# A change to a kernel

A Trainium2 kernel in raw Bass. Each change is traced through the code before it is run; then its result is given, and at the end why.

## The inputs

The reference program's inputs, by name, type and shape:

~~~text
x: float32 [4, 256, 256]
ctx_512: float32 [4, 256, 64]
mask_SxS2_bk1: bool [256, 256]
mask_BxS2_bf0: bool [4, 256]
g_xattn: float32 [2]
g_ffn: float32 [2]
L0_xattn_Wq: float32 [64, 64]
L0_xattn_Wk: float32 [64, 64]
L0_xattn_gamma_raw: float32 []
L0_ffn_gate_up_proj: float32 [4, 256, 512]
L0_ffn_down_proj: float32 [4, 256, 256]
L1_xattn_Wq: float32 [64, 64]
L1_xattn_bq: float32 [64]
L1_xattn_Wk: float32 [64, 64]
L1_xattn_bk: float32 [64]
L1_ffn_gate_w: float32 [256, 64]
L1_ffn_w_gate: float32 [64, 256, 96]
L1_ffn_w_up: float32 [64, 256, 96]
L1_ffn_w_down: float32 [64, 96, 256]
~~~

## The kernel

This version passes the check below. Parts that the changes do not touch are left out, as marked.

~~~python
from contextlib import ExitStack
import concourse.bass as bass
from concourse import mybir
F32 = mybir.dt.float32
U8 = mybir.dt.uint8
BF16 = mybir.dt.bfloat16
F16 = mybir.dt.float16
I32 = mybir.dt.int32
U32 = mybir.dt.uint32
ALU = mybir.AluOpType
ACT = mybir.ActivationFunctionType
P = 128
EPS = 1e-5
TOP_K_RATIO = 0.3
HEADS0 = 4
TOP_K_EXPERTS = 8
MASKED = -1e35
FLOOR = -1e30
REMOVED = -3e38
N_BANKS = 8
# ... lines 21 to 27 stand in the diff
OVER_AFTER = 36
LIST_AT = 13
PAIR_FACTOR = 1821
PAIR_SHIFT = 14
SUM_FROM = 88
def gated_layers_kernel(nc, x, ctx_in, mask_ss, mask_bs, g_xattn, g_ffn, wq0, wk0, gamma_raw, gate_up, down,
                        wq1, bq1, wk1, bk1, router_w, w_gate_up, w_down, out):
    B, S, D = x.shape
    C = ctx_in.shape[2]
    NT = B * S // P
    HB = S // P
    NE0, _, GU = gate_up.shape
    I0 = GU // 2
    KC = D // P
    IC = I0 // P
    T = B * S
    NE, I1 = 2 * w_down.shape[0], w_down.shape[1]
# ... lines 45 to 48 left out
    SIM_SCALE = 1.0 / (float(C // HEADS0) ** 0.5 * HEADS0)
    SCORE_SCALE = float(C) ** -0.5
    x_f = x.rearrange("b s d -> (b s) d").rearrange("(t p) d -> p t d", p=P)
    out_f = out.rearrange("b s d -> (b s) d").rearrange("(t p) d -> p t d", p=P)
    ctx_f = ctx_in.rearrange("b s d -> (b s) d").rearrange("(t p) d -> p t d", p=P)
    NR = PHASES * NE
    REGION = -(-(T // PHASES) // CAP) * CAP
    NP = NE // 2
    PAIRS = PHASES * NP
    UNITS = 2 * PAIRS
    HT = NT // PHASES
    MAX_OVER = T * TOP_K_EXPERTS // CAP + 1
    def pair_of_experts(p):
        return NP - 1 - p if p < NP else p - NP
# ... lines 63 to 76 stand in the diff
        def sem(name):
            return stack.enter_context(nc.semaphore(name))
        ident = sb("ident", [P, P])
        xs = sb("xs", [P, NT, D])
        ctx_rows = sb("ctx_rows", [P, NT, C])
        ctx_t = sb("ctx_t", [C, T])
        w_rows = sb("w_rows", [C, 4, C])
        w_t = sb("w_t", [C, 4, C])
        bias1 = sb("bias1", [C, 2])
        proj_rows = sb("proj_t", [P, 4, T])
        proj_t = proj_rows[0:C]
        sim = sb("sim", [P, NT, S])
        work = sb("work", [P, NT, S])
        top8 = sb("top8", [P, NT, ROUNDS, 8])
        adj = sb("adj", [P, NT, S])
        scores = sb("scores", [P, NT, S])
        x3 = scores
        mask_s8 = sb("mask_s8", [P, HB, S], U8)
        mask_b8 = sb("mask_b8", [P, B, S], U8)
        pen_s = sb("pen_s", [P, HB, S])
        pen_b = sb("pen_b", [P, B, S])
        pen = sb("pen", [P, NT, S])
# ... lines 99 to 111 left out
        base = sb("base", [P, NT, D])
        xn = sb("xn", [P, NT, D])
# ... lines 114 to 119 left out
        y0_t = sb("y0_t", [P, KC, T])
# ... lines 121 to 129 left out
        l_top = sb("l_top", [P, NT, TOP_K_EXPERTS])
# ... lines 131 to 137 left out
        before = sb("before", [P, P], BF16)
# ... lines 139 to 143 left out
        place8 = sb("place8", [P, NT, TOP_K_EXPERTS])
        place_at = sb("place_at", [P, NT, TOP_K_EXPERTS], U32)
        x_rows = sb("x_rows", [P, NT, D])
        empty_rows = sb("empty_rows", [P, 2 * D])
        pick_w = sb("pick_w", [P, NT, TOP_K_EXPERTS])
# ... lines 149 to 153 left out
        region_id = sb("region_id", [P, NR])
        over_y_row = sb("over_y_row", [P, NR])
        pick_over = sb("pick_over", [P, NT, TOP_K_EXPERTS])
        pick_pair = sb("pick_pair", [P, NT, TOP_K_EXPERTS])
        pick_slot = sb("pick_slot", [P, NT, TOP_K_EXPERTS])
        pick_int = sb("pick_int", [P, NT, TOP_K_EXPERTS], I32)
        gather_at = sb("gather_at", [P, NT, TOP_K_EXPERTS], U32)
        over_of = sb("over_of", [P, 8])
        over_of_i = sb("over_of_i", [P, 2], I32)
        over_diag = sb("over_diag", [P, 3, P])
        over_list = sb("over_list", [1, 3, P], I32)
        over_total = sb("over_total", [1, 4], I32)
# ... lines 166 to 180 stand in the diff
        x_slots = [x_home[0:CAP, n * 2 * D:(n + 1) * 2 * D].rearrange("p (h d) -> p h d", h=2) for n in range(X_RING)]
        y_home = down_w[:].rearrange("p e i d -> p (e i d)")
        y_slots = [y_home[0:CAP, n * 2 * D:(n + 1) * 2 * D].rearrange("p (h d) -> p h d", h=2) for n in range(Y_RING)]
        x_slots_t = flat(silu0)[:, 0:2 * KC * CAP].rearrange("p (n k c) -> p n k c", n=2, k=KC)
        silu1 = flat(up0)[0:I1, 0:2 * CAP].rearrange("p (n c) -> p n c", n=2)
        h1_t = flat(up0)[0:I1, 2 * CAP:4 * CAP].rearrange("p (n c) -> p n c", n=2)
        picked = h0_t[:].rearrange("p n i t -> p (n i t)").rearrange("p (k n) -> p k n", k=TOP_K_EXPERTS)
        gathered = flat(work).rearrange("p (n d) -> p n d", n=G_RING)
        over_home, cut = flat(xn_t), [0]
        def over_buffer(n):
            cut.append(cut[-1] + n)
            return over_home[:, cut[-2]:cut[-1]]
        over_x_row = over_buffer(D)[0:CAP]
        over_x_t = over_buffer(KC * CAP).rearrange("p (k c) -> p k c", k=KC)
        over_wgu = over_buffer(KC * 2 * I1).rearrange("p (k n) -> p k n", k=KC)
        over_wd = over_buffer(D)[0:I1]
        over_silu, over_h = over_buffer(CAP)[0:I1], over_buffer(CAP)[0:I1]
        over_y = over_buffer(D)[0:CAP]
        picked_part = over_buffer(TOP_K_EXPERTS * NE).rearrange("p (k n) -> p k n", k=TOP_K_EXPERTS)
# ... lines 200 to 202 left out
        bank_filled = sem("bank_filled")
# ... lines 204 to 215 left out
        ebias_ready, exp_ready, dead_ready = sem("ebias_ready"), sem("exp_ready"), sem("dead_ready")
        l_neg_ready, e_ready, rw_ready = sem("l_neg_ready"), sem("e_ready"), sem("rw_ready")
        consts_ready, rows_ready, rows_cleared = sem("consts_ready"), sem("rows_ready"), sem("rows_cleared")
        x3_ready, x_rows_ready = sem("x3_ready"), sem("x_rows_ready")
        chosen_ready, place_ready = sem("chosen_ready"), sem("place_ready")
        placed_a = [sem(f"placed_a{g}") for g in range(TOP_K_EXPERTS // 2)]
        placed_b = [sem(f"placed_b{b}") for b in range(B // 2)]
        x_landed = [sem(f"x_landed{n}") for n in range(X_RING)]
        w_landed = [sem(f"w_landed{n}") for n in range(W_RING)]
        y_landed = [sem(f"y_landed{n}") for n in range(Y_RING)]
        xt_filled, xt_copied, gu_filled = sem("xt_filled"), sem("xt_copied"), sem("gu_filled")
        silu1_ready, h_ready, y_filled, y_ready = sem("silu1_ready"), sem("h_ready"), sem("y_filled"), sem("y_ready")
        over_diag_ready, over_list_filled, over_ready = sem("over_diag_ready"), sem("over_list_filled"), sem("over_ready")
        over_x, over_w, over_landed = sem("over_x"), sem("over_w"), sem("over_landed")
# ... lines 230 to 232 left out
        y_cleared, gather_at_ready, summed = sem("y_cleared"), sem("gather_at_ready"), sem("summed")
# ... lines 234 to 243 left out
        F_SIM[0], F_SIM[1] = add_fill("sim", "dve"), add_fill("sim", "act")
        F_CTX[1] = add_fill("ctx", "act")
        F_PROJ[0, 1], F_PROJ[1, 1] = add_fill("q0", "act"), add_fill("k0", "act")
        F_SIM[2], F_SIM[3] = add_fill("sim", "act"), add_fill("sim", "act")
# ... lines 248 to 250 left out
        for b in range(B):
            F_SCORE[b] = add_fill("score", "act")
        F_ADJT, F_XNT, F_YT, F_XNT2, F_LOGIT = {}, {}, {}, {}, {}
# ... lines 254 to 270 left out
        F_YT[0], F_YT[1] = add_fill("yt", "dve"), add_fill("yt", "dve")
# ... lines 272 to 283 left out
        F_YT[2], F_YT[3] = add_fill("yt", "dve"), add_fill("yt", "dve")
# ... lines 285 to 299 left out
        def tiles_of(b):
            return range(0, NT) if b is None else range(b * HB, (b + 1) * HB)
        def span(b):
            return slice(tiles_of(b).start, tiles_of(b).stop)
        def xn_t_view(k, b, permuted):
            if permuted:
                return xn_t[:, k].rearrange("p (f e b g) -> p f e b g", f=2, e=NE0, b=B // 2)[:, b // 2, :, b % 2, :]
# ... lines 307 to 316 left out
        def load_over_entry(eng, n, j, most):
            return eng.value_load(over_list[0:1, n, bass.ds(j, 1)], min_val=0, max_val=most)
        OVER_XT, OVER_Y, OVER_GU = 6, 6, 7
        def pick_of(n):
            phase, m = n // (HT * TOP_K_EXPERTS), n % (HT * TOP_K_EXPERTS)
            return phase * HT + m % HT, (TOP_K_EXPERTS - 1 - m // HT)
        PICKS = NT * TOP_K_EXPERTS
        block = stack.enter_context(nc.Block())
        @block.sync
        def _(sp):
            sp.dma_start(ctx_rows[:], ctx_f).then_inc(ld["ctx"], 16)
# ... lines 328 to 331 left out
            sp.dma_start(xs[:], x_f).then_inc(ld["x"], 16)
            sp.dma_start(gates[:, 0:2], g_xattn.rearrange("(a n) -> a n", a=1).to_broadcast([P, 2])).then_inc(ld["gates"], 16)
            sp.dma_start(gates[:, 2:4], g_ffn.rearrange("(a n) -> a n", a=1).to_broadcast([P, 2])).then_inc(ld["gates"], 16)
            sp.dma_start(gates[:, 4:5], gamma_raw.to_broadcast([P, 1])).then_inc(ld["gates"], 16)
            sp.dma_start(mask_s8[:], mask_ss.rearrange("(h p) m -> p h m", p=P)).then_inc(ld["ms"], 16)
            sp.dma_start(mask_b8[:].rearrange("p b s -> p (b s)"), mask_bs.rearrange("(a b) s -> a (b s)", a=1).to_broadcast([P, B * S])).then_inc(ld["mb"], 16)
            for e in range(NE0):
                sp.dma_start(gu_w[:, e], gate_up[e].rearrange("(k p) n -> p k n", p=P)).then_inc(ld["gu"], 16)
            for e in range(NE0):
                sp.dma_start(down_w[:, e], down[e].rearrange("(k p) n -> p k n", p=P)).then_inc(ld["down"], 16)
            sp.dma_start(router[:], router_w.rearrange("(k p) n -> p k n", p=P)).then_inc(ld["router"], 16)
            sp.wait_ge(rows_ready, 1)
# ... lines 344 to 351 stand in the diff
                n, e = w_slot(p), pair_of_experts(p)
                if p >= W_RING:
# ... lines 354 to 370 stand in the diff
                sp.dma_start(over_wd, w_down[bass.ds(pair, 1), :, bass.ds(half, 1)].rearrange("a p h d -> p (a h d)")).then_inc(over_w, 16)
            def load_over_rows(first):
                sp.dma_start(over_x_row, rows_dram[bass.ds(first, 2 * CAP)].rearrange("(p h) d -> p h d", h=2)[:, 0]).then_inc(over_x, 16)
            def run_over():
                total_over = load_over(sp)
                with sp.Fori(0, total_over) as j:
                    first_next = load_over_entry(sp, 0, j + 1, NR * REGION)
                    pair_next = load_over_entry(sp, 1, j + 1, NP - 1)
                    half_next = load_over_entry(sp, 2, j + 1, 1)
                    sp.wait_ge(over_xt_filled, j + 1)
                    load_over_rows(first_next)
# ... lines 382 to 417 stand in the diff
                sp.dma_start(out_f[:, t], x3[:, t]).then_inc(stored, 16)
            sp.wait_ge(stored, 16 * NT)
            sp.wait_ge(over_x, total_over * 16 + 16)
            sp.wait_ge(over_w, total_over * 32 + 32)
            sp.sem_inc(over_begun, 1)
        @block.gpsimd
        def _(pool):
            pool.memset(ident[:], 0.0).then_inc(ident_zero, 1)
            pool.wait_ge(ident_zero, 1)
            pool.affine_select(out=ident[:], in_=ident[:], compare_op=ALU.not_equal, fill=1.0, base=0,
                               pattern=[[-1, P]], channel_multiplier=1).then_inc(ident_ready, 1)
            pool.memset(empty_rows[:], 0.0).then_inc(rows_ready, 1)
# ... lines 430 to 433 left out
            pool.iota(row_id[:], [[0, 1]], base=0, channel_multiplier=1, allow_small_or_imprecise_dtypes=True).then_inc(consts_ready, 1)
            pool.memset(twos_b[:], 2.0).then_inc(consts_ready, 1)
            pool.iota(region_id[:], [[1, NR]], base=0, channel_multiplier=0, allow_small_or_imprecise_dtypes=True).then_inc(consts_ready, 1)
            for n in range(PHASES):
                for h in range(2):
                    pool.iota(first_row[:, n].rearrange("p (q h) -> p q h", h=2)[:, :, h], [[2 * REGION, NP]], base=1 + h + n * NE * REGION,
                              channel_multiplier=0, allow_small_or_imprecise_dtypes=True).then_inc(consts_ready, 1)
            pool.wait_ge(consts_ready, 10)
            pool.affine_select(out=before[:], in_=twos_b[:], compare_op=ALU.is_gt, fill=0.0, base=0,
# ... lines 443 to 446 left out
            pool.tensor_scalar(pen_b[:], mask_b8[:], MASKED, None, ALU.mult).then_inc(pen_step, 1)
            pool.wait_ge(pen_step, 3)
            for b in range(B):
                for h in range(HB):
                    pool.tensor_tensor(pen[:, b * HB + h], pen_s[:, h], pen_b[:, b], ALU.add).then_inc(pen_ready, 1)
# ... lines 452 to 457 left out
            def up_times_silu(half, experts):
                for e in experts:
                    q = half * NE0 + e
                    emptied(pool, F_UP[q])
                    if q >= 2:
                        pool.wait_ge(bank_filled, F_DOWN[q - 2] + 1)
# ... lines 464 to 468 left out
            pool.tensor_scalar(a_scale[:], rstd[:, 0], coef[:, 2:3], 1.0, ALU.mult, ALU.add).then_inc(ab_ready, 1)
# ... lines 470 to 480 left out
            def scatter(t, k, placed):
                pool.indirect_dma_start(rows_dram, bass.IndirectOffsetOnAxis(ap=place_at[:, t, k:k + 1], axis=0),
                                        x_rows[:, t, :], None).then_inc(placed, 16)
            def place_first_half(placed_from, placed_to):
                for n in range(placed_from, placed_to):
                    g, t, k = n // (2 * HT), n // 2 % HT, 2 * (n // (2 * HT)) + n % 2
                    if n < 2 * HT and n % (2 * HB) == 0:
                        pool.wait_ge(rows_cleared, 16)
                        pool.wait_ge(place_ready, n // (2 * HB) + 1)
                        pool.wait_ge(x_rows_ready, HB * (n // (2 * HB) + 1))
                    scatter(t, k, placed_a[g])
# ... lines 492 to 499 left out
            place_first_half(13, HT * TOP_K_EXPERTS)
            for b in (2, 3):
                pool.wait_ge(place_ready, b + 1)
                pool.wait_ge(x_rows_ready, HB * (b + 1))
                for t in tiles_of(b):
                    for k in range(TOP_K_EXPERTS):
                        scatter(t, k, placed_b[b - B // 2])
            def gather(n):
# ... lines 508 to 510 left out
                pool.indirect_dma_start(gathered[:, n % G_RING], None, y_dram[0:Y_MAIN + Y_OVER] if t < HT else y_dram,
                                        bass.IndirectOffsetOnAxis(ap=gather_at[:, t, k:k + 1], axis=0)).then_inc(gather_landed[n % G_RING], 16)
# ... lines 513 to 515 left out
            y_stored(NP - 1)
            total_over = load_over(pool)
            pool.wait_ge(over_landed, total_over * 16 + 1)
            pool.sem_inc(over_begun, 1)
            pool.wait_ge(dead_ready, B)
# ... lines 521 to 523 left out
            for n in range(PICKS // 2, PICKS):
                if n % (2 * HT) == 0:
                    y_stored(PAIRS - 4 + (n - PICKS // 2) // (2 * HT))
                gather(n)
        @block.tensor
        def _(pe):
# ... lines 530 to 533 left out
            def transpose_ctx(half):
                begin(F_CTX[half])
                for t in range(NT // 2):
                    last = pe.transpose(bank(F_CTX[half])[0:C, t * P:(t + 1) * P], ctx_rows[:, half * (NT // 2) + t, :], ident[:])
                last.then_inc(bank_filled, 1)
            def project(w, half):
                i = F_PROJ[w, half]
                begin(i)
                pe.matmul(bank(i)[0:C, :], w_t[:, w, :], ctx_t[:, half * HALF:(half + 1) * HALF], start=True, stop=True).then_inc(bank_filled, 1)
            def query_times_key(layer, fill, b):
                begin(fill[b])
                for h in range(HB):
                    t = b * HB + h
                    last = pe.matmul(bank(fill[b])[:, h * S:(h + 1) * S], proj_t[:, 2 * layer, t * P:(t + 1) * P],
                                     proj_t[:, 2 * layer + 1, b * S:(b + 1) * S], start=True, stop=True)
                last.then_inc(bank_filled, 1)
# ... lines 550 to 555 left out
            last.then_inc(bank_filled, 1)
# ... lines 557 to 573 left out
            for b in range(B):
                query_times_key(1, F_SCORE, b)
            def transpose_adj(b):
                i = F_ADJT[b]
                begin(i)
                pe.wait_ge(adj_ready, HB * (b + 1))
                for h in range(HB):
                    for m in range(HB):
                        last = pe.transpose(bank(i)[:, h * S + m * P:h * S + (m + 1) * P],
                                            adj[:, b * HB + m, h * P:(h + 1) * P], ident[:])
                last.then_inc(bank_filled, 1)
            def transpose_normed(fill, rows, ready, b):
                i = fill[b]
                begin(i)
                pe.wait_ge(ready, HB * (b + 1))
                for k in range(KC):
                    for h in range(HB):
                        last = pe.transpose(bank(i)[:, k * S + h * P:k * S + (h + 1) * P],
                                            rows[:, b * HB + h, k * P:(k + 1) * P], ident[:])
                last.then_inc(bank_filled, 1)
            def expert_down0(q):
# ... lines 595 to 601 left out
                last.then_inc(bank_filled, 1)
            def expert_gate_up0(q):
                half, e = q // NE0, q % NE0
                for part, fill in enumerate((F_GATE[q], F_UP[q])):
                    begin(fill)
                    for ic in range(IC):
                        for k in range(KC):
                            c = part * I0 + ic * P
                            last = pe.matmul(bank(fill)[:, ic * TE:(ic + 1) * TE], gu_w[:, e, k, c:c + P],
                                             xn_t[:, k, half * HALF + e * TE:half * HALF + (e + 1) * TE], start=k == 0, stop=k == KC - 1)
                    last.then_inc(bank_filled, 1)
            def transpose_y0(b):
                emptied(pe, F_DOWN[b // 2 * NE0 + NE0 - 1])
                i = F_YT[b]
                begin(i)
                for h in range(HB):
                    for k in range(KC):
                        t = b * HB + h
                        last = pe.transpose(bank(i)[:, h * D + k * P:h * D + (k + 1) * P],
                                            y0_t[:, k, t * P:(t + 1) * P], ident[:])
                last.then_inc(bank_filled, 1)
            def router_logits(b):
# ... lines 624 to 626 left out
                for h in range(HB):
                    t = b * HB + h
# ... lines 629 to 631 left out
                last.then_inc(bank_filled, 1)
            transpose_adj(0)
            transpose_adj(1)
            transpose_normed(F_XNT, xn, xn_ready, 0)
            transpose_normed(F_XNT, xn, xn_ready, 1)
# ... lines 637 to 646 left out
            transpose_normed(F_XNT, xn, xn_ready, 2)
# ... lines 648 to 650 left out
            transpose_normed(F_XNT, xn, xn_ready, 3)
# ... lines 652 to 656 left out
            transpose_normed(F_XNT2, x_rows, x_rows_ready, 0)
            transpose_normed(F_XNT2, x_rows, x_rows_ready, 1)
# ... lines 659 to 664 left out
            def rank_rows(b):
# ... lines 666 to 668 left out
                for h in range(HB):
                    t = b * HB + h
                    at = bank(i)[:, h * NE:(h + 1) * NE]
                    first = t // (NT // PHASES) * (NT // PHASES)
                    for n in range(first, t):
                        pe.matmul(at, twos_b[:], chosen[:, n, :], start=n == first, stop=False)
                    last = pe.matmul(at, before[:], chosen[:, t, :], start=t == first, stop=True)
                last.then_inc(bank_filled, 1)
# ... lines 677 to 681 left out
            transpose_normed(F_XNT2, x_rows, x_rows_ready, 2)
            router_logits(2)
            transpose_normed(F_XNT2, x_rows, x_rows_ready, 3)
# ... lines 685 to 692 left out
            last.then_inc(bank_filled, 1)
            emptied(pe, F_COUNT)
            emptied(pe, F_LOGIT[B - 1])
            def transpose_slots(u):
                p, h = u // 2, u % 2
                if h == 0:
                    pe.wait_ge(x_landed[p % X_RING], 16 * (p // X_RING + 1))
                need(pe, xt_copied, u - 1)
                for k in range(KC):
                    last = pe.transpose(psum[:, h, k * CAP:(k + 1) * CAP], x_slots[p % X_RING][:, h, k * P:(k + 1) * P],
                                        ident[0:CAP, 0:CAP])
                last.then_inc(xt_filled, 1)
            def gate_up1(u):
                p, h = u // 2, u % 2
                pe.wait_ge(xt_copied, u + 1)
                if h == 0:
                    pe.wait_ge(w_landed[w_slot(p)], 32 * w_round(p))
                need(pe, h_ready, u - 1)
                for part in range(2):
                    for k in range(KC):
                        last = pe.matmul(psum[0:I1, 2 + h, part * CAP:(part + 1) * CAP], wgu[w_slot(p)][:, h, k, part * I1:(part + 1) * I1],
                                         x_slots_t[:, h, k, :], start=k == 0, stop=k == KC - 1)
                last.then_inc(gu_filled, 1)
            def down1(u):
# ... lines 717 to 719 left out
                pe.matmul(psum[0:CAP, 4 + h, 0:D], h1_t[:, h], wd[w_slot(p)][:, h], start=True, stop=True).then_inc(y_filled, 1)
# ... lines 721 to 724 left out
            def run_over():
                total_over = load_over(pe)
                with pe.Fori(0, total_over) as j:
                    pe.wait_ge(over_x, j * 16 + 16)
                    pe.wait_ge(over_y_ready, j + 1)
                    pe.sem_inc(over_begun, 1)
                    for k in range(KC):
                        last = pe.transpose(psum[:, OVER_XT, k * CAP:(k + 1) * CAP], over_x_row[:, k * P:(k + 1) * P], ident[0:CAP, 0:CAP])
                    last.then_inc(over_xt_filled, 1)
                    pe.wait_ge(over_xt_copied, j + 1)
                    pe.wait_ge(over_w, j * 32 + 32)
                    pe.sem_inc(over_begun, 1)
                    for part in range(2):
                        for k in range(KC):
                            last = pe.matmul(psum[0:I1, OVER_GU, part * CAP:(part + 1) * CAP], over_wgu[:, k, part * I1:(part + 1) * I1],
                                             over_x_t[:, k, :], start=k == 0, stop=k == KC - 1)
                    last.then_inc(over_gu_filled, 1)
                    pe.wait_ge(over_h_ready, j + 1)
                    pe.sem_inc(over_begun, 1)
                    pe.matmul(psum[0:CAP, OVER_Y, KC * CAP:KC * CAP + D], over_h, over_wd, start=True, stop=True).then_inc(over_y_filled, 1)
            transpose_slots(0)
            transpose_slots(1)
            for u in range(UNITS):
                if u == LIST_AT:
                    list_over()
                if u == 2 * OVER_AFTER:
                    run_over()
# ... lines 752 to 758 left out
        def _(act):
            def filled(i):
                act.wait_ge(bank_filled, i + 1)
# ... lines 762 to 777 left out
            copy_scaled(sim, F_SIM, 1, SIM_SCALE)
# ... lines 779 to 781 left out
            copy_scaled(sim, F_SIM, 2, SIM_SCALE)
            copy_scaled(sim, F_SIM, 3, SIM_SCALE)
# ... lines 784 to 786 left out
            for b in range(B):
                emptied(act, F_SIM[b])
                act.activation(adj[:, span(b)], sim[:, span(b)], ACT.Sigmoid).then_inc(sig_ready, 1)
# ... lines 790 to 793 left out
            for b in range(B):
                copy_scaled(scores, F_SCORE, b, SCORE_SCALE)
            act.wait_ge(ab_ready, 2)
            for t in range(NT):
                act.activation(base[:, t], xs[:, t], ACT.Identity, bias=a_shift[:, t:t + 1], scale=a_scale[:, t:t + 1]).then_inc(base_ready, 1)
            def normalise(n, b):
                act.wait_ge(shift_ready, layernorm_count(n, b))
                for t in tiles_of(b):
                    dst, ready = (x_rows[:, t], x_rows_ready) if n == 3 else (xn[:, t], xn_ready)
                    act.activation(dst, xs[:, t], ACT.Identity, bias=shift[:, n, t:t + 1], scale=rstd[:, n, t:t + 1]).then_inc(ready, 1)
# ... lines 804 to 808 left out
            def evacuate_down(q):
                filled(F_DOWN[q])
                half, e = q // NE0, q % NE0
                for k in range(KC):
                    last = act.copy(y0_t[:, k, half * HALF:(half + 1) * HALF].rearrange("p (n e) -> p e n", e=NE0)[:, e],
# ... lines 814 to 822 left out
            def exp_scores(b):
                for t in tiles_of(b):
                    act.wait_ge(ebias_ready, t + 1)
                    act.activation(work[:, t], work[:, t], ACT.Exp, bias=exp_bias[:, t:t + 1], scale=rstd[:, 2, t:t + 1],
                                   accum_out=row_sum[:, t:t + 1]).then_inc(exp_ready, 1)
            def copy_logits(b):
                filled(F_LOGIT[b])
                act.copy(logits[:, span(b)].rearrange("p h n -> p (h n)"), bank(F_LOGIT[b])[:, 0:HB * NE]).then_inc(evac["act"], 1)
# ... lines 831 to 834 left out
            def finish_x3(b):
                act.wait_ge(dead_ready, b + 1)
                for t in tiles_of(b):
                    act.activation(x3[:, t], xs[:, t], ACT.Identity, bias=dead_nan[:, t:t + 1]).then_inc(x3_ready, 1)
# ... lines 839 to 887 left out
            def silu_gate(u):
                act.wait_ge(gu_filled, u + 1)
                need(act, h_ready, u - 1)
                act.activation(silu1[:, u % 2], psum[0:I1, 2 + u % 2, 0:CAP], ACT.Silu).then_inc(silu1_ready, 1)
# ... lines 892 to 896 left out
                act.copy(y_slots[p % Y_RING][:, h], psum[0:CAP, 4 + h, 0:D]).then_inc(y_ready, 1)
            def run_over():
                total_over = load_over(act)
                act.sem_inc(over_y_ready, 1)
                with act.Fori(0, total_over) as j:
                    act.wait_ge(over_gu_filled, j + 1)
                    act.activation(over_silu, psum[0:I1, OVER_GU, 0:CAP], ACT.Silu).then_inc(over_silu_ready, 1)
                    act.wait_ge(over_y_filled, j + 1)
                    act.wait_ge(over_landed, j * 16 + 1)
                    act.copy(over_y, psum[0:CAP, OVER_Y, KC * CAP:KC * CAP + D]).then_inc(over_y_ready, 1)
            def store_y(p):
# ... lines 908 to 924 stand in the diff
        def _(dve):
            steps = [0]
            def link(ins):
                steps[0] += 1
                ins.then_inc(dve_step, 1)
                dve.wait_ge(dve_step, steps[0])
            def filled(i):
                dve.wait_ge(bank_filled, i + 1)
            def statistics(n, b):
                tiles, both = tiles_of(b), span(b)
                for t in tiles:
                    last = dve.bn_stats(stats[:, t], xs[:, t])
# ... lines 937 to 941 left out
                dve.tensor_scalar(var_eps[:, n, both], mv[:, n, both, 1], EPS, None, ALU.add).then_inc(var_ready, 1)
# ... lines 943 to 947 left out
            dve.tensor_scalar(sim[:, 0:HB, :].rearrange("p h s -> p (h s)"), bank(F_SIM[0]), SIM_SCALE, None,
                              ALU.mult).then_inc(evac["dve"], 1)
            def keep_top(b):
                emptied(dve, F_SIM[b])
                tiles = range(b * HB, (b + 1) * HB)
                for r in range(ROUNDS):
                    for t in tiles:
                        if r:
                            dve.wait_ge(rest_ready, t % HB + 1 + HB * ((ROUNDS - 1) * b + r - 1))
                        dve.max(top8[:, t, r], (work if r else sim)[:, t]).then_inc(top8_ready, 1)
                    if r < ROUNDS - 1:
                        for t in tiles:
                            dve.wait_ge(top8_ready, t % HB + 1 + HB * (ROUNDS * b + r))
                            dve.match_replace(work[:, t], top8[:, t, r], (work if r else sim)[:, t], REMOVED).then_inc(rest_ready, 1)
                dve.wait_ge(top8_ready, HB * ROUNDS * (b + 1))
                dve.wait_ge(sig_ready, b + 1)
                for t in tiles:
                    kth = top8[:, t, (TOPK - 1) // 8, (TOPK - 1) % 8:(TOPK - 1) % 8 + 1]
                    dve.scalar_tensor_tensor(out=adj[:, t], in0=sim[:, t], scalar=kth, in1=adj[:, t], op0=ALU.is_ge,
# ... lines 967 to 974 left out
            def mix_adjacencies(b):
                two = span(b)
                filled(F_ADJT[b])
                dve.tensor_tensor(adj[:, two].rearrange("p h s -> p (h s)"), adj[:, two].rearrange("p h s -> p (h s)"),
                                  bank(F_ADJT[b]), ALU.add).then_inc(evac["dve"], 1)
                emptied(dve, F_ADJT[b])
                dve.wait_ge(base_ready, HB * (b + 1))
                link(dve.scalar_tensor_tensor(out=xs[:, two], in0=adj[:, two], scalar=coef[:, 1:2], in1=base[:, two],
                                              op0=ALU.mult, op1=ALU.add))
            def add_layer0(b):
                filled(F_YT[b])
                dve.scalar_tensor_tensor(out=xs[:, span(b)].rearrange("p h s -> p (h s)"), in0=bank(F_YT[b]),
                                         scalar=tg[:, 2:3], in1=xs[:, span(b)].rearrange("p h s -> p (h s)"),
                                         op0=ALU.mult, op1=ALU.add).then_inc(evac["dve"], 1)
                emptied(dve, F_YT[b])
            def masked_scores(b):
                tiles = tiles_of(b)
                dve.wait_ge(rstd_ready, layernorm_count(2, b))
                for t in tiles:
                    last = dve.scalar_tensor_tensor(out=work[:, t], in0=xs[:, t], scalar=mv[:, 2, t, 0:1], in1=scores[:, t],
                                                    op0=ALU.subtract, op1=ALU.mult)
                link(last)
                for t in tiles:
                    last = dve.tensor_tensor_reduce(out=work[:, t], in0=work[:, t], in1=pen[:, t], scale=1.0, scalar=FLOOR,
                                                    op0=ALU.add, op1=ALU.max, accum_out=row_max[:, t:t + 1])
                link(last)
                for t in tiles:
                    dve.scalar_tensor_tensor(out=exp_bias[:, t:t + 1], in0=row_max[:, t:t + 1], scalar=-1.0,
                                             in1=rstd[:, 2, t:t + 1], op0=ALU.mult, op1=ALU.mult).then_inc(ebias_ready, 1)
            def add_softmax(b):
# ... lines 1005 to 1012 left out
                for t in tiles:
                    last = dve.scalar_tensor_tensor(out=xs[:, t], in0=work[:, t], scalar=inv_sum[:, t:t + 1], in1=xs[:, t],
                                                    op0=ALU.mult, op1=ALU.add)
# ... lines 1016 to 1028 left out
            def place_rows(b):
# ... lines 1030 to 1033 left out
                dve.tensor_tensor(place[:, both], bank(F_RANK[b])[:, 0:HB * NE].rearrange("p (h e) -> p h e", h=HB),
                                  first_row[:, 1 - b // 2].rearrange("p (a e) -> p a e", a=1).to_broadcast([P, HB, NE]), ALU.add).then_inc(evac["dve"], 1)
# ... lines 1036 to 1040 left out
                dve.tensor_scalar(place_at[:, both], place8[:, both], -1.0, None, ALU.add).then_inc(place_ready, 1)
# ... lines 1042 to 1055 left out
            emptied(dve, F_SCORE[B - 1])
# ... lines 1057 to 1078 left out
            dve.tensor_scalar(n_over[:], bank(F_COUNT)[:, 0:NR], 1.0, -1.0, ALU.max, ALU.add).then_inc(evac["dve"], 1)
            emptied(dve, F_COUNT)
            def list_over(step):
# ... lines 1082 to 1085 left out
                elif step == 1:
                    link(dve.tensor_copy(n_over[:], n_over_i[:, 1]))
                    link(dve.tensor_scalar(n_over[:, 0:1], n_over[:, 0:1], 1.0, None, ALU.add))
                elif step == 2:
                    link(dve.tensor_tensor_scan(over_end[:], n_over[:], zeros[:], 0.0, ALU.add, ALU.add))
                elif step == 3:
                    dve.tensor_copy(over_total[0:1, 0:1], over_end[0:1, NR - 1:NR])
                    link(dve.tensor_scalar(list_scratch[:, 0], over_end[:], row_id[:], 0.0, ALU.is_le, ALU.add, accum_out=region))
                elif step == 4:
                    link(dve.scalar_tensor_tensor(out=list_scratch[:, 1], in0=over_end[:], scalar=row_id[:], in1=n_over[:],
                                                  op0=ALU.is_le, op1=ALU.mult, accum_out=chunk))
                    link(dve.tensor_scalar(region, region, float(NR - 1), None, ALU.min))
                elif step == 5:
                    link(dve.tensor_tensor(chunk, row_id[:], chunk, ALU.subtract))
                    link(dve.tensor_scalar(later, region, 0.0, None, ALU.is_gt))
                    link(dve.tensor_tensor(chunk, chunk, later, ALU.add))
# ... lines 1102 to 1106 left out
                elif step == 7:
                    link(dve.tensor_copy(pair, over_of_i[:, 1:2]))
                    link(dve.scalar_tensor_tensor(out=second, in0=pair, scalar=-2.0, in1=region, op0=ALU.mult, op1=ALU.add))
                    link(dve.scalar_tensor_tensor(out=chunk, in0=chunk, scalar=float(2 * CAP), in1=second, op0=ALU.mult, op1=ALU.add))
                elif step == 8:
                    link(dve.scalar_tensor_tensor(out=chunk, in0=pair, scalar=float(2 * REGION), in1=chunk, op0=ALU.mult, op1=ALU.add))
                    link(dve.tensor_scalar(later, pair, float(NP), -float(NP), ALU.is_ge, ALU.mult))
                    link(dve.tensor_tensor(pair, pair, later, ALU.add))
# ... lines 1115 to 1122 left out
                elif step == 10:
                    link(dve.tensor_tensor(over_y_row[:], over_end[:], n_over[:], ALU.subtract))
                    link(dve.tensor_scalar(over_y_row[:], over_y_row[:], float(CAP), -float(CAP), ALU.mult, ALU.add))
                elif step == 11:
                    link(dve.tensor_scalar(over_y_row[:, 0:1], over_y_row[:, 0:1], float(CAP), None, ALU.add))
            def router_weights(b, step):
# ... lines 1129 to 1139 left out
                else:
                    dve.tensor_tensor(rw[:, both], e_val[:, both], e_scale[:, both].rearrange("p (t a) -> p t a", a=1).to_broadcast([P, HB, NE]),
                                      ALU.mult).then_inc(rw_ready, 1)
            def find_picks(t, step):
                def of_picks(row):
                    return row.rearrange("p (a n) -> p a n", a=1).to_broadcast([P, TOP_K_EXPERTS, NE])
                if step == 0:
                    at = place8[:, t].rearrange("p (k a) -> p k a", a=1).to_broadcast([P, TOP_K_EXPERTS, NE])
# ... lines 1148 to 1150 left out
                elif step == 2:
                    link(dve.tensor_reduce(pick_w[:, t], picked_part, mybir.AxisListType.X, ALU.add))
                elif step == 3:
                    link(dve.tensor_tensor(picked_part, picked, of_picks(over_y_row[:, NE:NR] if t < HT else over_y_row[:, 0:NE]), ALU.mult))
                else:
                    link(dve.tensor_reduce(pick_over[:, t], picked_part, mybir.AxisListType.X, ALU.add))
            def find_y_rows(step):
                if step == 0:
                    link(dve.tensor_scalar(pick_int[:], place_at[:].bitcast(I32), 7, None, ALU.arith_shift_right))
                    link(dve.tensor_scalar(pick_int[:], pick_int[:], PAIR_FACTOR, None, ALU.mult))
                elif step == 1:
                    link(dve.tensor_scalar(pick_int[:], pick_int[:], PAIR_SHIFT, None, ALU.arith_shift_right))
                    link(dve.tensor_copy(pick_pair[:], pick_int[:]))
                elif step == 2:
                    link(dve.scalar_tensor_tensor(out=pick_slot[:], in0=pick_pair[:], scalar=-2.0 * REGION, in1=place8[:], op0=ALU.mult, op1=ALU.add))
                    link(dve.tensor_scalar(pick_int[:], pick_slot[:], -1.0, None, ALU.add))
                elif step == 3:
                    link(dve.tensor_scalar(pick_int[:], pick_int[:], 1, None, ALU.arith_shift_right))
# ... lines 1169 to 1178 stand in the diff
                    dve.tensor_tensor(gather_at[:], pick_pair[:], pick_over[:], ALU.add).then_inc(gather_at_ready, 1)
            def add_pick(n):
                t, k = pick_of(n)
                dve.wait_ge(gather_landed[n % G_RING], 16 * (n // G_RING + 1))
                need(dve, summed, n - HT + 1)
                dve.scalar_tensor_tensor(out=x3[:, t], in0=gathered[:, n % G_RING], scalar=pick_w[:, t, k:k + 1], in1=x3[:, t],
                                         op0=ALU.mult, op1=ALU.add).then_inc(summed, 1)
            LIST_FROM = 1
            WEIGHTS_FROM = LIST_FROM + 14
            FIND_FROM = WEIGHTS_FROM + 3 * B
            ROWS_FROM = FIND_FROM + 5 * NT
            dve.wait_ge(h0_ready, 2 * NE0)
            dve.wait_ge(x3_ready, NT)
            def copy_slots_t(u):
                dve.wait_ge(xt_filled, u + 1)
                need(dve, gu_filled, u - 1)
                dve.tensor_copy(x_slots_t[:, u % 2].rearrange("p k n -> p (k n)"), psum[:, u % 2, 0:KC * CAP]).then_inc(xt_copied, 1)
            def up_times_silu1(u):
                dve.wait_ge(silu1_ready, u + 1)
                need(dve, y_filled, u - 1)
                dve.tensor_tensor(h1_t[:, u % 2], silu1[:, u % 2], psum[0:I1, 2 + u % 2, CAP:2 * CAP], ALU.mult).then_inc(h_ready, 1)
            def run_over():
                total_over = load_over(dve)
                with dve.Fori(0, total_over) as j:
                    dve.wait_ge(over_xt_filled, j + 1)
                    dve.tensor_copy(over_x_t.rearrange("p k n -> p (k n)"), psum[:, OVER_XT, 0:KC * CAP]).then_inc(over_xt_copied, 1)
                    dve.wait_ge(over_silu_ready, j + 1)
                    dve.tensor_tensor(over_h, over_silu, psum[0:I1, OVER_GU, CAP:2 * CAP], ALU.mult).then_inc(over_h_ready, 1)
            copy_slots_t(0)
            copy_slots_t(1)
            for u in range(UNITS):
                if u == 2 * OVER_AFTER:
                    run_over()
# ... lines 1212 to 1229 left out
def kernel(**inputs):
# ... lines 1231 to 1236 left out
    for name in _INS:
# ... lines 1238 to 1241 left out
        args.append(nc.dram_tensor(f"in_{name}", a.shape, _mybir.dt.from_np(a.dtype), kind="ExternalInput").ap())
    gate_up = _np.concatenate([_np.asarray(inputs["L1_ffn_w_gate"]), _np.asarray(inputs["L1_ffn_w_up"])], axis=2)
    n_experts, d_model, d_both = gate_up.shape
# ... lines 1245 to 1247 left out
    down = down.reshape(n_experts // 2, 2, down.shape[1], d_model).transpose(0, 2, 1, 3)
    for name, a in (("L1_ffn_w_gate_up", gate_up), ("L1_ffn_w_down", down)):
        a = _np.ascontiguousarray(a)
        arrays[f"in_{name}"] = a
        args.append(nc.dram_tensor(f"in_{name}", a.shape, _mybir.dt.from_np(a.dtype), kind="ExternalInput").ap())
    x = arrays["in_x"]
    out = nc.dram_tensor("out_0", x.shape, _mybir.dt.from_np(x.dtype), kind="ExternalOutput").ap()
# ... lines 1255 to 1257 left out
~~~

## The check

Each version is built for the chip and then run in the instruction-level simulator with its race detector on. The run must end, and the outputs must be finite and agree with the reference within bounds. A version can fail by a data race, a semaphore race, a deadlock, NaN or inf, wrong values, a read of memory that it has not written, or a refusal by the build. The simulator fills memory that was never written with NaN and refuses most reads of bytes that still belong to an earlier tile.

## Change 1, to the kernel above

~~~diff
--- before.py
+++ after.py
@@ -21,7 +21,7 @@
 BANK = 512
 PHASES = 2
 CAP = 96
-W_RING = 16
+W_RING = 21
 X_RING = 8
 Y_RING = 4
 G_RING = 8
@@ -63,14 +63,14 @@
     def pair_row(p):
         return (pair_of_experts(p) + (NP if p < NP else 0)) * 2 * REGION
     def w_slot(p):
-        return p % W_RING if p < NP else W_RING - 1 - (p - NP) % W_RING
+        return (p if p < NP else NP - 1 - pair_of_experts(p)) % W_RING
     def w_round(p):
-        return p // W_RING + 1 if p < NP else NP // W_RING + (p - NP) // W_RING
+        return p // W_RING + 1 if p < NP else len(range(w_slot(p), NP, W_RING)) + (p - NP) // W_RING
     rows_dram = nc.dram_tensor("expert_rows", [NR * REGION + 2 * CAP, D], F32, kind="Internal").ap()
     Y_MAIN, Y_OVER = NP * 2 * CAP, (-(-(T * TOP_K_EXPERTS) // CAP // 2) * 2 + 2) * CAP
     y_dram = nc.dram_tensor("expert_y", [2 * Y_MAIN + Y_OVER, D], F32, kind="Internal").ap()
     def y_row(p):
-        return pair_of_experts(p) * 2 * CAP + (0 if p < NP else Y_MAIN + Y_OVER)
+        return Y_OVER + pair_of_experts(p) * 2 * CAP + (0 if p < NP else Y_MAIN)
     with ExitStack() as stack:
         def sb(name, shape, dt=F32):
             return stack.enter_context(nc.sbuf_tensor(name, shape, dt))
@@ -166,15 +166,17 @@
         def flat(home):
             return home[:].rearrange("p t s -> p (t s)")
         WG, WD = 2 * KC * 2 * I1, 2 * D
-        wgu_own = sb("wgu", [P, 1, 4 * WG])
-        homes = [flat(t) for t in (base, adj, sim, xn, pen, y0_t)]
-        wgu_at = [flat(wgu_own)[:, n * WG:(n + 1) * WG] for n in range(4)]
+        wgu_own = sb("wgu", [P, 1, 7 * WG])
+        wd_own = sb("wd", [P, 1, 3 * WD])
+        homes = [flat(t) for t in (base, adj, sim, xn, pen, y0_t, xs)]
+        wgu_at = [flat(wgu_own)[:, n * WG:(n + 1) * WG] for n in range(7)]
         for home in homes:
             wgu_at += [home[:, n * WG:(n + 1) * WG] for n in range(2)]
-        proj_flat, pen_b_flat = flat(proj_rows), flat(pen_b)
-        wd_at = [proj_flat[0:I1, n * WD:(n + 1) * WD] for n in range(8)]
-        wd_at += [home[0:I1, 2 * WG:2 * WG + WD] for home in homes[0:5]]
-        wd_at += [pen_b_flat[0:I1, 0:WD], homes[5][0:I1, 2 * WG:2 * WG + WD], pen_b_flat[0:I1, WD:2 * WD]]
+        proj_flat, pen_b_flat, wd_flat, ctx_flat = flat(proj_rows), flat(pen_b), flat(wd_own), flat(ctx_rows)
+        in_home = [home[0:I1, 2 * WG:2 * WG + WD] for home in homes]
+        wd_at = [proj_flat[0:I1, n * WD:(n + 1) * WD] for n in range(8)] + [wd_flat[0:I1, n * WD:(n + 1) * WD] for n in range(3)]
+        wd_at += [ctx_flat[0:I1, 0:WD], in_home[0], in_home[1], in_home[2]]
+        wd_at += [in_home[3], in_home[4], pen_b_flat[0:I1, 0:WD], in_home[5], pen_b_flat[0:I1, WD:2 * WD], in_home[6]]
         wgu = [w.rearrange("p (h k n) -> p h k n", h=2, k=KC) for w in wgu_at]
         wd = [w.rearrange("p (h d) -> p h d", h=2) for w in wd_at]
         x_home = gu_w[:].rearrange("p e k n -> p (e k n)")
@@ -344,8 +346,9 @@
             by_pair = rows_dram[0:NR * REGION].rearrange("(e r) d -> e (r d)", e=PAIRS)
             sp.dma_start(by_pair[:, 0:2 * CAP * D].rearrange("e (p n) -> p e n", p=CAP),
                          empty_rows[0:CAP].rearrange("p (a n) -> p a n", a=1).to_broadcast([CAP, PAIRS, 2 * D])).then_inc(rows_cleared, 16)
-            later_y = y_dram[Y_MAIN:].rearrange("(e p h) d -> p e (h d)", p=CAP, h=2)
-            sp.dma_start(later_y, empty_rows[0:CAP].rearrange("p (a n) -> p a n", a=1).to_broadcast(list(later_y.shape))).then_inc(y_cleared, 16)
+            def clear_y(first, last):
+                part = y_dram[first:last].rearrange("(e p h) d -> p e (h d)", p=CAP, h=2)
+                sp.dma_start(part, empty_rows[0:CAP].rearrange("p (a n) -> p a n", a=1).to_broadcast(list(part.shape))).then_inc(y_cleared, 16)
             def load_weights(p):
                 if NP <= p < NP + W_RING:
                     return
@@ -354,17 +357,11 @@
                     sp.wait_ge(y_filled, 2 * (p - W_RING) + 2)
                 sp.dma_start(wgu[n].rearrange("p h k n -> p (h k n)"), w_gate_up[e].rearrange("p h n -> p (h n)")).then_inc(w_landed[n], 16)
                 sp.dma_start(wd[n].rearrange("p h d -> p (h d)"), w_down[e].rearrange("p h d -> p (h d)")).then_inc(w_landed[n], 16)
-            def load_rows(p):
-                n = p % X_RING
+            def load_first_rows(p):
                 if p < TOP_K_EXPERTS // 2:
                     sp.wait_ge(placed_a[p], 16 * 2 * HT)
-                if p == NP:
-                    for placed in placed_b:
-                        sp.wait_ge(placed, 16 * HB * TOP_K_EXPERTS)
-                if p >= X_RING:
-                    sp.wait_ge(xt_filled, 2 * (p - X_RING) + 2)
-                sp.dma_start(x_slots[n].rearrange("p h d -> p (h d)"),
-                             rows_dram[pair_row(p):pair_row(p) + 2 * CAP].rearrange("(p h) d -> p (h d)", h=2)).then_inc(x_landed[n], 16)
+                sp.dma_start(x_slots[p].rearrange("p h d -> p (h d)"),
+                             rows_dram[pair_row(p):pair_row(p) + 2 * CAP].rearrange("(p h) d -> p (h d)", h=2)).then_inc(x_landed[p], 16)
             def load_over_weights(pair, half):
                 sp.dma_start(over_wgu.rearrange("p k n -> p (k n)"),
                              w_gate_up[bass.ds(pair, 1), :, bass.ds(half, 1)].rearrange("a p h n -> p (a h n)")).then_inc(over_w, 16)
@@ -382,36 +379,40 @@
                     sp.wait_ge(over_y_filled, j + 1)
                     load_over_weights(pair_next, half_next)
                     sp.wait_ge(over_y_ready, j + 2)
-                    sp.dma_start(y_dram[bass.ds(j * CAP + Y_MAIN, CAP)], over_y).then_inc(over_landed, 16)
+                    sp.dma_start(y_dram[bass.ds(j * CAP, CAP)], over_y).then_inc(over_landed, 16)
                 return total_over
             emptied(sp, F_SCORE[B - 1])
-            for p in range(4):
+            for p in range(7):
                 load_weights(p)
+            clear_y(0, Y_OVER)
+            clear_y(y_row(PAIRS - 3), y_row(PAIRS - 1) + 2 * CAP)
             sp.wait_ge(var_ready, layernorm_count(1, B - 1))
-            for p in range(4, 10):
+            for p in range(7, 13):
                 load_weights(p)
             sp.wait_ge(bank_filled, F_XNT[B - 1] + 1)
-            for p in range(10, 12):
-                load_weights(p)
-            sp.wait_ge(ebias_ready, NT)
-            sp.wait_ge(bank_filled, F_YT[B - 1] + 1)
-            for p in range(12, W_RING):
+            for p in range(13, 15):
                 load_weights(p)
             sp.wait_ge(bank_filled, F_UP[2 * NE0 - 1] + 1)
             for p in range(X_RING):
-                load_rows(p)
-            for p in range(PAIRS):
-                if p == OVER_AFTER - 1:
-                    sp.wait_ge(y_cleared, 16)
-                    total_over = run_over()
-                if p + X_RING < PAIRS:
-                    load_rows(p + X_RING)
-                if p + X_RING == NP:
+                load_first_rows(p)
+            sp.wait_ge(bank_filled, F_YT[B - 1] + 1)
+            sp.wait_ge(ebias_ready, NT)
+            for p in range(15, 19):
+                load_weights(p)
+            sp.wait_ge(x3_ready, NT)
+            sp.wait_ge(x_rows_ready, NT)
+            for p in range(19, W_RING):
+                load_weights(p)
+            for p in range(W_RING, PAIRS):
+                if p == NP:
+                    for placed in placed_b:
+                        sp.wait_ge(placed, 16 * HB * TOP_K_EXPERTS)
                     load_over_rows(0)
                     load_over_weights(0, 0)
                     sp.sem_inc(over_landed, 1)
-                if p + W_RING < PAIRS:
-                    load_weights(p + W_RING)
+                    sp.wait_ge(y_cleared, 32)
+                    total_over = run_over()
+                load_weights(p)
             for n in [HT * TOP_K_EXPERTS - HT + t for t in range(HT)] + [PICKS - HT + t for t in range(HT)]:
                 t = pick_of(n)[0]
                 sp.wait_ge(summed, n + 1)
@@ -908,17 +909,28 @@
                 n = p % Y_RING
                 act.wait_ge(y_ready, 2 * p + 2)
                 if p == NP:
-                    act.wait_ge(y_cleared, 16)
+                    act.wait_ge(y_cleared, 32)
                 act.dma_start(y_dram[y_row(p):y_row(p) + 2 * CAP].rearrange("(p h) d -> p (h d)", h=2),
                               y_slots[n].rearrange("p h d -> p (h d)")).then_inc(y_landed[n], 16)
+            def load_rows(p):
+                n = p % X_RING
+                if p == NP:
+                    for placed in placed_b:
+                        act.wait_ge(placed, 16 * HB * TOP_K_EXPERTS)
+                act.wait_ge(xt_filled, 2 * (p - X_RING) + 2)
+                act.dma_start(x_slots[n].rearrange("p h d -> p (h d)"),
+                              rows_dram[pair_row(p):pair_row(p) + 2 * CAP].rearrange("(p h) d -> p (h d)", h=2)).then_inc(x_landed[n], 16)
             for u in range(UNITS):
                 if u == 2 * OVER_AFTER:
                     run_over()
                 silu_gate(u)
                 if u:
                     copy_y(u - 1)
-                if u >= 3 and u % 2:
-                    store_y(u // 2 - 1)
+                if u % 2:
+                    if u // 2 + X_RING < PAIRS:
+                        load_rows(u // 2 + X_RING)
+                    if u >= 3:
+                        store_y(u // 2 - 1)
             copy_y(UNITS - 1)
             store_y(PAIRS - 1)
         @block.vector
@@ -1169,10 +1181,9 @@
                     link(dve.tensor_tensor(pick_over[:], pick_over[:], pick_int[:], ALU.add))
                 elif step == 4:
                     link(dve.scalar_tensor_tensor(out=pick_pair[:], in0=pick_pair[:], scalar=-2.0 * (REGION - CAP), in1=place8[:], op0=ALU.mult, op1=ALU.add))
-                    dve.tensor_scalar(pick_pair[:, 0:HT], pick_pair[:, 0:HT], -1.0 - Y_MAIN, None, ALU.add)
+                    dve.tensor_scalar(pick_pair[:, 0:HT], pick_pair[:, 0:HT], -1.0 - Y_MAIN + Y_OVER, None, ALU.add)
                     link(dve.tensor_scalar(pick_pair[:, HT:NT], pick_pair[:, HT:NT], -1.0 + Y_MAIN + Y_OVER, None, ALU.add))
                 elif step == 5:
-                    link(dve.tensor_scalar(pick_over[:], pick_over[:], float(Y_MAIN), None, ALU.add))
                     link(dve.tensor_tensor(pick_over[:], pick_over[:], pick_pair[:], ALU.subtract))
                 elif step == 6:
                     link(dve.scalar_tensor_tensor(out=pick_over[:], in0=pick_slot[:], scalar=2.0 * CAP, in1=pick_over[:], op0=ALU.is_gt, op1=ALU.mult))
~~~

### Trace

1. Hunks in order.
- `W_RING` 16 to 21, with new `w_slot` and `w_round`.
- `y_row` puts the overflow block first in `y_dram`.
- Weight homes: `wgu_own` 7 wide, new `wd_own`, `xs` and `ctx_rows` as homes.
- `clear_y` clears two parts on `y_cleared`.
- `load_rows` splits: SP keeps `load_first_rows` (p 0..7), ACT gets `load_rows` (p 8 and up).
- Overflow store goes to `j * CAP`. SP's sequence is reordered and its `run_over` moves to p == NP.
- ACT waits `y_cleared` 32 and issues row loads at odd u.
- DVE: address constants in `find_y_rows`.

2. Shapes. A bank of 512 holds HB*S, so S = 256 and HB = 2. `for b in (2, 3)` gives B = 4, T = 1024, NT = 8, HT = 4. D = 256, KC = 2. REGION = ceil(512/96)*96 = 576, and 2*576/128 = 9 agrees with 1821/2^14. The old mirrored ring of 16 fits NP = 32, PAIRS = 64, UNITS = 128; NP is inferred.

3. Weight ring. For p >= 32 the slot is (63-p)%21. p = 32 gives 10, where p = 31 put expert pair 0. p = 52 gives 11, where p = 11 put pair 20. The skip covers 32..52, mirrors 31..11, exactly the last 21 loads. p = 53 gives slot 10, whose last user is p = 32; its wait is `y_filled` 2*32+2 = 66, so pair 32 is finished. Rounds: p = 32 is len{10,31} = 2; p = 43 (slot 20) is 1; p = 53 is 2+1 = 3; p = 63 (slot 0) is 3, after loads 0, 21, 63. Counts match.

4. Homes. `wgu_at` has 7+14 = 21 entries, `wd_at` 8+3+4+6 = 21.
- p 0..6 use own space and `proj_rows` after `emptied(sp, F_SCORE[B - 1])`; the last query-key products are done.
- p 7..12 take base, adj, sim, the eighth proj piece, `wd_own`, `ctx_rows`, base's tail. `layernorm_count(1, B - 1)` follows `mix_adjacencies`, the last printed reader of base and adj. `ctx_rows` was read by `transpose_ctx`, on which the scores depend.
- p 13, 14 take xn after the last F_XNT, plus tails of adj and sim.
- p 15..18 take pen and y0_t after F_YT and `ebias_ready` NT.
- p 19, 20 take xs. Its late readers are `normalise(3, b)` and `finish_x3`; `x_rows_ready` NT and `x3_ready` NT cover both.
No printed reader is left uncovered.

5. Space. The growth is 3*WG + 3*WD floats; the full total cannot be formed because declarations are omitted. Five semaphores are added; the printed ones are below the 256 on the core, of which some are reserved.

6. Y addresses. `pick_pair` is the global pair, NP+e for t < HT. Step 4 yields place8 + Y_MAIN + 192e - 1 - Y_MAIN + Y_OVER in local terms, equal to `y_row(p)` for p < NP. The later half adds Y_MAIN+Y_OVER, as the new `y_row` does. Overflow rows now start at 0, so dropping the `Y_MAIN` addition is consistent. Gathers for t < HT read `[0:Y_MAIN + Y_OVER]`: overflow plus first main block. This closes.

7. Clearing. Y_OVER = 88*96 divides by 192 (44). The second part covers pairs 61..63. Second-half gathers begin after `y_stored(PAIRS - 4)` = pair 60, so only those three could be unwritten, and they are cleared. The two DMAs share one semaphore, but both waiters ask for the full 32. `sem_inc(over_landed, 1)` precedes the SP wait; the pool needs `total_over * 16 + 1`, total is at least 1 through `n_over[:, 0:1]` plus 1, and the overflow store follows the clear wait. Ordered.

8. Can SP's earlier `run_over` hang? It blocks at p = 32 until PE reaches u = 72. PE needs weights only through pair 35 until then, resident by the reuse, and ACT now supplies the rows. p = 53 is needed much later. ACT at u = 49 waits `placed_b` for p = 32; the pool issues those scatters before its gathers. No cycle in the printed lines.

9. Row loads. The old SP loop passed `sp.wait_ge(placed_a[p], 16 * 2 * HT)` for p = 0,1,2,3 before it could issue p = 8. Does ACT keep that? At u = 1 it does `silu_gate(1)`, then `load_rows(8)`, whose only wait is `act.wait_ge(xt_filled, 2 * (p - X_RING) + 2)` = 2. The p == NP branch does not apply.
`xt_filled` 2 means pair 0's two transposes ended. They wait `x_landed[0]` >= 16, which descends only from `placed_a[0]`. `gu_filled` 2 adds `xt_copied` and `w_landed[0]`, neither tied to placement. If PE transposes two units ahead (its loop body is omitted), pair 1 adds `placed_a[1]`. `placed_a[2]` and `placed_a[3]` remain absent.

10. Are the bytes the same? `placed_a[g]` covers k = 2g, 2g+1. SP's stepwise waits fit picks in falling place order: pair 31 receives only k 0,1, and by the fourth load every k can occur. p = 8 reads expert pair 23, experts 46 and 47, a legal target for k = 4..7. The scatters write `rows_dram` through `place_at[:, t, k:k + 1]`, and ACT reads `pair_row(8)` with no wait after groups 2 and 3. p = 9 at u = 3 inherits at most `placed_a[2]` on the same lookahead; p = 10 at u = 5 can inherit all four.

11. Could a queue order this? The scatters go out from the pool, the read from ACT. The Trainium skill's DMA page says two DMAs are not ordered even through one engine, and only the completion semaphore at its full count gives order. Could another engine wait for the groups? DVE enters on `h0_ready` and `x3_ready`; the printed pool has no wait on `placed_a`; `placed_b` enters ACT only at p = 32. The lines on ACT before its loop are omitted, but the diff adds none there. The order stays open.

12. `x_landed[n]` now has increments from SP and then ACT, but `xt_filled` follows PE's wait on the previous round, so counts do not mix. SBUF reuse of the slot is covered too.

13. Forecast: the ring, homes, Y layout and hang checks close. The loads of p = 8 and likely p = 9 lost the waits for the later scatter groups, an unordered DRAM write and read. It is expected to be reported as a data race; if the detector does not follow indirect rows and the scatters have finished by then, the version could still pass.

Verdict before the run: it fails with a data race (chance of passing: 36 in 100).

### Result

The version failed with a data race.

~~~text
RaceCondition: Single-core race (core 0)
READ(expert_rows) without proper synchronization with prior op WRITE(expert_rows) that updates placed_a2 to 16, but this READ only waited on placed_a2 >= 0. Both are SDMA packets (numbered per (queue, engine) ring, over the whole run, in the order their producers registered them): prior is packet #16 on SWDGE queue 0 (qPoolDynamic) engine 4; current is packets on HWDGE queue of Activation (qActDynamicHW) engines 0,1,2,3,4,5,6,7,8,9,10,11,12,13,14,15 (#0 on engine 0): different DMA queues, and nothing but a waited semaphore orders packets across queues. Remedy: wait the earlier DMA's semaphore  [cut]
Prior Instruction I-506 :  PL DMACopy out=[dt.float32@expert_rows_set:[[256, 73920], [1, 256]]] in=[dt.float32@x_rows_set:[[2048, 128], [1, 256]], dt.uint32@place_at_set+4:[[64, 128], [1, 1]], R[Pool_last_index_504]] queue=qPoolDynamic mode=Copy oob_is_err=True cce_op=AluOpType.bypass single_packet=False ant_dge_precooked=False  update:S[placed_a2]+=16
Current Instruction I-3221 : ACT DMACopy wait:S[xt_filled]>=2 out=[dt.float32@gu_w_set:[[4096, 96], [1, 512]]] in=[dt.float32@expert_rows_set+16220160:[[512, 96], [1, 512]]] queue=qActDynamicHW mode=Copy oob_is_err=True cce_op=AluOpType.bypass single_packet=False ant_dge_precooked=True  update:S[x_landed0]+=16
~~~

## Trying a fix

Steps 9 and 10 found this: the ACT load with `xt_filled` >= 2 is p = 8, reading `expert_rows` while I-506's `placed_a2` scatter is unordered. ACT must wait for all four groups at 16 * 2 * HT before p = 8; its program order then covers p = 9 onward.

~~~diff
--- before.py
+++ after.py
@@ -918,4 +918,7 @@
                     for placed in placed_b:
                         act.wait_ge(placed, 16 * HB * TOP_K_EXPERTS)
+                if p == X_RING:
+                    for placed in placed_a:
+                        act.wait_ge(placed, 16 * 2 * HT)
                 act.wait_ge(xt_filled, 2 * (p - X_RING) + 2)
                 act.dma_start(x_slots[n].rearrange("p h d -> p (h d)"),
~~~

Each group has 2 * HT scatters of 16, so 128 is its full count and all of them land before ACT issues p = 8. The new risk is a cycle: ACT now stops at u = 1 for the pool, whose omitted lines between the scatter batches likely need nothing from ACT's loop. The first race may also have hidden another fault in the weight homes or in `y_dram`. Passing is the likelier outcome. Chance of passing: 80 in 100.

The patched version passed the check.

The run confirms that four waits of 128 on ACT before `p` = 8 close the race, and that no cycle or second fault shows in the check; the patched version was not run on a chip. The patch cures the fault. ACT now stops at `u` = 1 for the scatter groups that PE first meets with pairs 2 and 3; these are the same four counts that SP had waited for before `p` = 8. That the pool needs nothing from ACT's loop was a guess at left-out lines.

## Why change 1 failed

A wait for a DMA's full completion count orders a DMA that reads what it wrote, and the same engine or queue is no substitute; the rule comes from the Trainium skill's DMA page. In the passing kernel SP issued `p` = 8 after its own waits on all four `placed_a` groups, so its program order protected the load. The change issues that load from ACT, where no wait reaches `placed_a[2]`. A chip is exposed too: the load could fetch rows before the scatter lands, and the sums would be wrong. How often that happens is not run.

The trace in hindsight. Steps 9 and 10 decided it. Recounting found one slip: step 9 has ACT go from `silu_gate(1)` straight to `load_rows(8)`, but the loop runs `copy_y(u - 1)`, here `copy_y(0)`, between them. Its waits are in left-out lines; the message shows that they brought no `placed_a2`, so the conclusion stands. The message settles NP: 73920 - 192 = 73728 = 128 * 576, so NR = 128 and NP = 32, as step 2 inferred. On the doubt in step 13, the message shows that the detector does not overlook this indirect write. It prints the whole of `expert_rows` as the output, so it does not show whether the detector follows the single rows. The lookahead in steps 9 and 10, the pool and PE order in step 8 and the ACT start in step 11 rested on left-out lines. That `p` = 9 lost its wait is likely, not shown. The patched version keeps the new weight ring, homes and Y layout, and the row loads from `p` = 8 up on ACT, and it passed.

To carry over. When a load moves to another engine's queue, list the waits that earlier iterations had already met on the old engine, and check that each producer's full count reaches the new issuer, directly or through a chain of waits.
